# Mamba selective-scan block with layer norms and a gated feed-forward

A Trainium2 kernel in Tile, and a series of changes to it. Each change is traced through the code, then its result is given.

`front` normalises a 512-token block, projects it, runs a four-tap convolution and writes the step sizes and scan inputs to DRAM tiles. The main loop walks 16 groups of 16 channel pairs per block: `delta_mm` broadcasts step sizes into PSUM through TensorE, `exp_step` exponentiates on ScalarE, `scan_step` runs the recurrence on VectorE in `ring`, and `contract` reduces over states on TensorE. `y_half` and `back` gate the result, project it, add the residual and run the feed-forward. Apart from the first block's `front`, which runs before the loop, these generators are advanced by `dense_step`, mostly between scan steps under a credit. `tc.manual_schedule()` keeps the instruction order of the code, tile dependencies order the engines, and tags with a fixed number of buffers supply the slots.

## The inputs

The reference program's inputs, by name, type and shape:

~~~text
L0_attn_x: float32 [4, 2048, 256]
L0_attn_ln_w: float32 [256]
L0_attn_ln_b: float32 [256]
L0_attn_W_in: float32 [256, 1024]
L0_attn_conv_w: float32 [512, 1, 4]
L0_attn_conv_b: float32 [512]
L0_attn_W_xproj: float32 [512, 144]
L0_attn_W_dt: float32 [16, 512]
L0_attn_b_dt: float32 [512]
L0_attn_A_log: float32 [512, 64]
L0_attn_D: float32 [512]
L0_attn_W_out: float32 [512, 256]
L0_ffn_w_gate: int32 [768, 256]
L0_ffn_w_up: int32 [768, 256]
L0_ffn_w_down: int32 [256, 768]
~~~

## The kernel

This version passes the check below.

~~~python
import numpy as np
from contextlib import ExitStack
import concourse.bass as bass
import concourse.tile as tile
import concourse.bacc as _bacc
from concourse import mybir
from concourse.bass_utils import run_bass_kernel_spmd
from concourse.masks import make_identity
from concourse._compat import with_exitstack
F32 = mybir.dt.float32
BF16 = mybir.dt.bfloat16
I32 = mybir.dt.int32
AF = mybir.ActivationFunctionType
ALU = mybir.AluOpType
PSUM = bass.MemoryType.PSUM
DRAM = bass.MemoryType.DRAM
P = 128
T = 512
DM = 256
DI = 512
NS = 64
HID = 768
EPS = 1e-5
NSLOT = 6
EXP_LN = "natural_log_exp_and_others"
DVE_PAIRS = 3
LA = 3
C_AT = [0, 0] + [round(64 * k / 15) for k in range(1, 16)] + [64] * 16
EVAC_AT = [10, 18]
EXT_AT = 20
LOAD_AT = [15, 2, 5, 8]
RATE = 450
CLUSTER_AT = (12, 13)
def layout_constants():
    sel = np.zeros((128, 4, 128), np.float32)
    for j in range(4):
        for s in range(3):
            for d in range(2):
                for p in range(4):
                    sel[j * 32 + s * 8 + d * 4 + p, p, d * 64 : (d + 1) * 64] = 1.0
    ext = np.zeros((128, 8, 32), np.float32)
    perm = np.zeros((128, 128), np.float32)
    for cg in range(4):
        for i in range(2):
            for t in range(8):
                for d in range(2):
                    c = (t % 2) * 16 + d * 8 + cg * 2 + i
                    ext[cg * 32 + i * 16 + 2 * t + d, t, c] = 1.0
                    perm[(t // 2) * 32 + c, d * 64 + (cg * 2 + i) * 8 + t] = 1.0
    return sel, ext, perm
@with_exitstack
def mamba_ffn_kernel(
    ctx: ExitStack,
    tc: tile.TileContext,
    x, ln_w, ln_b, W_in, conv_w, conv_b, W_xproj, W_dt, b_dt, A_log, Dp, W_out,
    w_gate, w_up, w_down, sel, ext, perm, out,
):
    nc = tc.nc
    B, L, _ = x.shape
    NQ = L // T
    ctx.enter_context(tc.manual_schedule())
    cp = ctx.enter_context(tc.tile_pool(name="cp", bufs=1))
    wk = ctx.enter_context(tc.tile_pool(name="wk", bufs=1))
    pd = ctx.enter_context(tc.tile_pool(name="pd", bufs=2, space=PSUM))
    pe = ctx.enter_context(tc.tile_pool(name="pe", bufs=4, space=PSUM))
    pc = ctx.enter_context(tc.tile_pool(name="pc", bufs=2, space=PSUM))
    dr = ctx.enter_context(tc.tile_pool(name="dr", bufs=2, space=DRAM))
    held = [0]
    def done():
        held[0] -= 1
    def dense_ps(name):
        held[0] += 1
        return pd.tile([P, T], F32, tag="dense", name=name)
    def w8(name):
        return wk.tile([P, 4, T], F32, tag="w8", name=name, bufs=2)
    def w4(name):
        return wk.tile([P, 2, T], F32, tag="w4", name=name, bufs=3)
    def w2(name):
        return wk.tile([P, T], F32, tag="w2", name=name, bufs=4)
    def w1(name):
        return wk.tile([P, T], BF16, tag="w1", name=name, bufs=3)
    def small(name, n):
        return wk.tile([P, n], F32, tag="sm%d" % n, name=name, bufs=4)
    nc.scalar.preload_act_table_set(EXP_LN)
    ident = cp.tile([P, P], F32, tag="ident", name="ident")
    make_identity(nc, ident)
    eps = cp.tile([P, 1], F32, tag="eps", name="eps")
    nc.vector.memset(eps, EPS)
    ring = cp.tile([P, NSLOT, 8, T], F32, tag="ring", name="ring")
    win = cp.tile([P, 2, 2 * DI], F32, tag="win", name="win")
    nc.sync.dma_start(win, W_in.rearrange("(k p) n -> p k n", p=P))
    wx = cp.tile([P, 4, 16], F32, tag="wx", name="wx")
    wxp = cp.tile([P, 4, 32], F32, tag="wxp", name="wxp")
    wbc = cp.tile([P, 4, 128], F32, tag="wbc", name="wbc")
    wxv = W_xproj.rearrange("(k p) n -> p k n", p=P)
    nc.sync.dma_start(wx, wxv[:, :, 0:16])
    nc.sync.dma_start(wbc, wxv[:, :, 16:144])
    nc.vector.memset(wxp, 0.0)
    nc.vector.tensor_copy(wxp[:, :, 0:16], wx)
    wdt = cp.tile([P, DI], F32, tag="wdt", name="wdt")
    nc.vector.memset(wdt, 0.0)
    for k in range(4):
        nc.sync.dma_start(wdt[32 * k : 32 * k + 16, :], W_dt)
    wout = cp.tile([P, 4, DM], F32, tag="wout", name="wout")
    nc.sync.dma_start(wout, W_out.rearrange("(k p) n -> p k n", p=P))
    cw = cp.tile([P, 4, 4], F32, tag="cw", name="cw")
    nc.sync.dma_start(cw, conv_w.rearrange("(k p) o t -> p k (o t)", p=P))
    cb = cp.tile([P, 4], F32, tag="cb", name="cb")
    nc.sync.dma_start(cb, conv_b.rearrange("(k p) -> p k", p=P))
    bdt = cp.tile([P, 4], F32, tag="bdt", name="bdt")
    nc.sync.dma_start(bdt, b_dt.rearrange("(k p) -> p k", p=P))
    dd = cp.tile([P, 4], F32, tag="dd", name="dd")
    nc.sync.dma_start(dd, Dp.rearrange("(k p) -> p k", p=P))
    lnw = cp.tile([P, 2], F32, tag="lnw", name="lnw")
    nc.sync.dma_start(lnw, ln_w.rearrange("(k p) -> p k", p=P))
    lnb = cp.tile([P, 2], F32, tag="lnb", name="lnb")
    nc.sync.dma_start(lnb, ln_b.rearrange("(k p) -> p k", p=P))
    selb = cp.tile([P, 4, P], BF16, tag="selb", name="selb")
    st = w2("selst")
    nc.sync.dma_start(st, sel.rearrange("k p m -> k (p m)"))
    nc.vector.tensor_copy(selb.rearrange("k p m -> k (p m)"), st)
    exs = cp.tile([P, 8, 32], F32, tag="exs", name="exs")
    nc.sync.dma_start(exs, ext)
    prm = cp.tile([P, P], F32, tag="prm", name="prm")
    nc.sync.dma_start(prm, perm)
    a2 = cp.tile([P, 2, P], F32, tag="a2", name="a2")
    al = w2("al")[:, 0:256]
    alv = al.rearrange("p (d j n) -> p j d n", d=2, j=2)
    nc.sync.dma_start(
        al.rearrange("p (k n) -> p k n", k=4), A_log.rearrange("(k p) n -> p k n", p=P)
    )
    al2 = w2("al2")[:, 0:256]
    al2v = al2.rearrange("p (j d n) -> p j d n", d=2, j=2)
    nc.vector.tensor_copy(al2v, alv)
    pa = dense_ps("pa")
    for j in range(2):
        nc.tensor.transpose(pa[:, j * P : (j + 1) * P], al2[:, j * P : (j + 1) * P], ident)
    a2f = a2.rearrange("p j n -> p (j n)")
    nc.scalar.activation(a2f, pa[:, 0:256], AF.Exp)
    nc.vector.tensor_scalar(a2f, a2f, -1.0, None, ALU.mult)
    wgu = cp.tile([P, 2, 2 * HID], F32, tag="wgu", name="wgu")
    wd = cp.tile([P, 6, DM], F32, tag="wd", name="wd")
    for m, src in enumerate((w_gate, w_up)):
        for k in range(6):
            ti = wk.tile([P, DM], I32, tag="w2", name="wi%d_%d" % (m, k), bufs=4)
            nc.sync.dma_start(ti, src[k * P : (k + 1) * P, :])
            tf = w2("wf%d_%d" % (m, k))[:, 0:DM]
            nc.vector.tensor_scalar(tf, ti, 1.0 / 127.0, None, ALU.mult)
            pw = dense_ps("pw%d_%d" % (m, k))
            for c in range(2):
                nc.tensor.transpose(
                    pw[:, c * P : (c + 1) * P], tf[:, c * P : (c + 1) * P], ident
                )
            nc.scalar.copy(
                wgu[:, :, m * HID + k * P : m * HID + (k + 1) * P],
                pw[:, 0:256].rearrange("p (c m) -> p c m", c=2),
            )
    for c in range(2):
        for k3 in range(3):
            ti = wk.tile([P, DM], I32, tag="w2", name="wdi%d_%d" % (c, k3), bufs=4)
            nc.sync.dma_start(
                ti, w_down[c * P : (c + 1) * P, k3 * DM : (k3 + 1) * DM]
            )
            tf = w2("wdf%d_%d" % (c, k3))[:, 0:DM]
            nc.vector.tensor_scalar(tf, ti, 1.0 / 127.0, None, ALU.mult)
            pw = dense_ps("pwd%d_%d" % (c, k3))
            for j in range(2):
                nc.tensor.transpose(
                    pw[:, j * P : (j + 1) * P], tf[:, j * P : (j + 1) * P], ident
                )
            nc.scalar.copy(
                wd[:, k3 * 2 : k3 * 2 + 2, c * P : (c + 1) * P],
                pw[:, 0:256].rearrange("p (j m) -> p j m", j=2),
            )
    cz = cp.tile([P, 64, 32], F32, tag="cz", name="cz")
    nc.vector.memset(cz.rearrange("p a b -> p (a b)"), 0.0)
    carry = cp.tile([P, 256], F32, tag="carry", name="carry")
    ctail = cp.tile([P, 4, 3], F32, tag="ctail", name="ctail")
    def layer_stats(src, name):
        mv = wk.tile([P, 4, 2], F32, tag="mv", name="mv" + name, bufs=2)
        for s in range(4):
            st = wk.tile([P, 6], F32, tag="bst", name="st%s%d" % (name, s), bufs=4)
            nc.vector.bn_stats(st, src[:, s, :])
            nc.vector.bn_aggr(mv[:, s, :], st)
            if s == 1:
                yield
        ve = small("ve" + name, 4)
        nc.vector.tensor_scalar(ve, mv[:, :, 1], EPS, None, ALU.add)
        yield
        yield
        return mv, ve
    def layer_scale(stats, name):
        mv, ve = stats
        rs = small("rs" + name, 4)
        nc.scalar.activation(rs, ve, AF.Ln)
        nc.scalar.activation(rs, rs, AF.Exp, scale=-0.5)
        yield
        yield
        t = small("nt" + name, 4)
        nc.vector.tensor_tensor(t, rs, rs, ALU.mult)
        nc.vector.scalar_tensor_tensor(t, t, -0.5, ve, ALU.mult, ALU.mult)
        nc.vector.scalar_tensor_tensor(rs, t, 1.5, rs, ALU.add, ALU.mult)
        nm = small("nm" + name, 4)
        nc.vector.scalar_tensor_tensor(nm, mv[:, :, 0], -1.0, rs, ALU.mult, ALU.mult)
        return rs, nm
    def as_tok(t):
        return t.rearrange("p a t -> p (a t)").rearrange("p (s c) -> p s c", s=4)
    def normalise(dst, src, sc):
        rs, nm = sc
        for s in range(4):
            nc.scalar.activation(
                dst[:, s, :], src[:, s, :], AF.Identity, bias=nm[:, s : s + 1], scale=rs[:, s : s + 1]
            )
            if s == 1:
                yield
        yield
    def stream(jobs):
        pend = None
        for mms, ev in jobs:
            ps = None
            for f, cost in mms:
                if pend:
                    pend[0](pend[1])
                    done()
                    pend = None
                ps = f(ps)
                yield cost
            pend = (ev, ps)
        pend[0](pend[1])
        done()
        yield
    def transposes(src, c, name):
        def f(ps):
            ps = dense_ps("pt%s_%d" % (name, c))
            for s in range(4):
                nc.tensor.transpose(ps[:, s * P : (s + 1) * P], src[:, s, c * P : (c + 1) * P], ident)
            return ps
        return [(f, 440)]
    def project(w, o, xT, name):
        def piece(c):
            def f(ps):
                if c == 0:
                    ps = dense_ps(name)
                nc.tensor.matmul(ps, w[:, c, o : o + P], xT[:, c, :], start=(c == 0), stop=(c == 1))
                return ps
            return f
        return [(piece(0), 860), (piece(1), 860)]
    def front(F):
        nm_, b, q = F["nm"], F["b"], F["q"]
        xt = as_tok(w4("x" + nm_))
        tok = x[b, q * T : (q + 1) * T, :].rearrange("(s p) c -> p s c", p=P)
        nc.sync.dma_start(xt, tok)
        for _ in range(8):
            yield
        mv = yield from layer_stats(xt, "a" + nm_)
        sc = yield from layer_scale(mv, "a" + nm_)
        xn = as_tok(w4("xn" + nm_))
        yield from normalise(xn, xt, sc)
        mv = yield from layer_stats(xn, "b" + nm_)
        sc = yield from layer_scale(mv, "b" + nm_)
        nc.vector.tensor_tensor(xt, xt, xn, ALU.add)
        rsum = dr.tile([P, 4, DM], F32, tag="rsum", name="rsum" + nm_)
        nc.sync.dma_start(rsum, xt)
        yield
        yield from normalise(xn, xn, sc)
        xnT = w4("xnT" + nm_)
        def ev_t(c):
            def ev(ps):
                nc.scalar.activation(
                    xnT[:, c, :], ps, AF.Identity, bias=lnb[:, c : c + 1], scale=lnw[:, c : c + 1]
                )
            return ev
        yield from stream([(transposes(xn, c, "f" + nm_), ev_t(c)) for c in range(2)])
        u = w8("u" + nm_)
        xis = {}
        def conv(k):
            xi = xis.pop(k)
            for j in range(3):
                nc.vector.scalar_tensor_tensor(
                    u[:, k, :], xi[:, j : j + T], cw[:, k, j : j + 1], u[:, k, :], ALU.mult, ALU.add
                )
            nc.vector.tensor_copy(ctail[:, k, :], xi[:, T : T + 3])
        def halo(k):
            if k not in xis:
                xi = wk.tile([P, T + 3], F32, tag="xi", name="xi%s_%d" % (nm_, k), bufs=2)
                xis[k] = xi
                if q == 0:
                    nc.vector.memset(xi[:, 0:3], 0.0)
                else:
                    nc.vector.tensor_copy(xi[:, 0:3], ctail[:, k, :])
            return xis[k]
        halo(0)
        def ev_x(k):
            def ev(ps):
                xi = halo(k)
                nc.scalar.copy(xi[:, 3 : T + 3], ps)
                nc.scalar.activation(
                    u[:, k, :], ps, AF.Identity, bias=cb[:, k : k + 1], scale=cw[:, k, 3:4]
                )
                if k:
                    conv(k - 1)
                if k < 3:
                    halo(k + 1)
            return ev
        szs = []
        def ev_z(k):
            def ev(ps):
                if k == 0:
                    conv(3)
                if k % 2 == 0:
                    szs.append(w4("sz%s_%d" % (nm_, k)))
                nc.scalar.copy(szs[k // 2][:, k % 2, :], ps)
            return ev
        jobs = [(project(win, k * P, xnT, "pi%s_%d" % (nm_, k)), ev_x(k)) for k in range(4)]
        jobs += [(project(win, DI + k * P, xnT, "pz%s_%d" % (nm_, k)), ev_z(k)) for k in range(4)]
        yield from stream(jobs)
        yield -1
        nc.scalar.activation(u, u, AF.Silu)
        for h in range(2):
            nc.scalar.activation(szs[h], szs[h], AF.Silu)
        nc.scalar.preload_act_table_set(EXP_LN)
        yield
        szd = dr.tile([P, 4, T], F32, tag="szd", name="szd" + nm_)
        qd = dr.tile([P, 4, T], F32, tag="qd", name="qd" + nm_)
        b2 = wk.tile([P, T], F32, tag="b2", name="b2" + nm_, bufs=2)
        c2 = wk.tile([P, T], F32, tag="c2", name="c2" + nm_, bufs=1)
        dtr = w2("dtr" + nm_)
        def mm_bc(k):
            def f(ps):
                if k == 0:
                    ps = dense_ps("pb" + nm_)
                nc.tensor.matmul(ps, wbc[:, k, :], u[:, k, :], start=(k == 0), stop=(k == 3))
                return ps
            return f
        def ev_bc(ps):
            nc.scalar.copy(b2[0:64, :], ps[0:64, :])
            nc.scalar.copy(c2[64:128, :], ps[64:128, :])
            nc.sync.dma_start(b2[64:128, :], b2[0:64, :])
            nc.sync.dma_start(c2[0:64, :], c2[64:128, :])
        def mm_dt(ps):
            ps = dense_ps("pdt" + nm_)
            for k in range(4):
                nc.tensor.matmul(
                    ps[32 * k : 32 * k + 32, :], wxp[:, k, :], u[:, k, :], start=True, stop=True
                )
            return ps
        def ev_dt(ps):
            nc.scalar.copy(dtr, ps)
        yield from stream(
            [([(mm_dt, 940)], ev_dt), ([(mm_bc(k), 860) for k in range(4)], ev_bc)]
        )
        F.update(b2=b2, c2=c2, dusc=[], dsc=[])
        for n, k in enumerate((0, 2, 1, 3)):
            if n % 2 == 0:
                dusc = dr.tile([2, P, T], F32, tag="dusc%d" % (n // 2), name="dusc%s_%d" % (nm_, n))
                dsc = dr.tile([3, 2, P, T], BF16, tag="dsc%d" % (n // 2), name="dsc%s_%d" % (nm_, n))
            pv = dense_ps("pv%s_%d" % (nm_, k))
            nc.tensor.matmul(pv, wdt[:, k * P : (k + 1) * P], dtr, start=True, stop=True)
            yield 860
            e = w2("e%s_%d" % (nm_, k))
            nc.scalar.activation(e, pv, AF.Abs, bias=bdt[:, k : k + 1])
            r = w2("r%s_%d" % (nm_, k))
            nc.scalar.activation(r, pv, AF.Relu, bias=bdt[:, k : k + 1])
            done()
            nc.scalar.activation(e, e, AF.Exp, scale=-1.0)
            yield
            yield
            w = w2("w%s_%d" % (nm_, k))
            nc.vector.tensor_scalar(w, e, 1.0, None, ALU.add)
            nc.vector.scalar_tensor_tensor(e, w, -1.0, e, ALU.add, ALU.subtract)
            yield
            yield
            nc.scalar.activation(w, w, AF.Ln)
            yield
            nc.vector.tensor_tensor(w, w, e, ALU.subtract)
            nc.vector.tensor_tensor(r, r, w, ALU.add)
            nc.vector.tensor_tensor(w, r, u[:, k, :], ALU.mult)
            nc.sync.dma_start(dusc[n % 2], w)
            yield
            yield
            hi = w1("hi%s_%d" % (nm_, k))
            nc.scalar.copy(hi, r)
            yield
            nc.vector.tensor_tensor(e, r, hi, ALU.subtract)
            yield
            yield
            mid = w1("mid%s_%d" % (nm_, k))
            nc.scalar.copy(mid, e)
            yield
            lo = w1("lo%s_%d" % (nm_, k))
            nc.vector.tensor_tensor(lo, e, mid, ALU.subtract)
            for i, part in enumerate((hi, mid, lo)):
                nc.sync.dma_start(dsc[i, n % 2], part)
            if n % 2 == 1:
                F["dusc"].append(dusc)
                F["dsc"].append(dsc)
        for k in range(4):
            qq = w2("qq%s_%d" % (nm_, k))
            nc.vector.scalar_tensor_tensor(
                qq, u[:, k, :], dd[:, k : k + 1], szs[k // 2][:, k % 2, :], ALU.mult, ALU.mult
            )
            nc.sync.dma_start(qd[:, k, :], qq)
            if k % 2 == 1:
                nc.sync.dma_start(szd[:, k - 1 : k + 1, :], szs[k // 2])
            yield
        F.update(rsum=rsum, szd=szd, qd=qd)
    def y_half(F, hf):
        nm_ = F["nm"]
        if hf == 0:
            F["y2"] = w8("y2" + nm_)
        y2 = F["y2"]
        for rh in range(2):
            py = dense_ps("py%s_%d_%d" % (nm_, hf, rh))
            for r in range(4):
                nc.tensor.matmul(
                    py[:, r * P : (r + 1) * P], F["yt"][:, rh * 4 + r, :], prm, start=True, stop=True
                )
            yv = y2.rearrange("p (d h) t -> p d h t", d=2)[:, :, hf, rh * 256 : (rh + 1) * 256]
            yv4 = yv.rearrange("p d (r t) -> p d r t", r=4)
            ld = []
            for w, d_ in enumerate((F["szd"], F["qd"])):
                t_ = wk.tile([P, T], F32, tag="yl", name="yl%s_%d_%d_%d" % (nm_, hf, rh, w), bufs=2)
                nc.sync.dma_start(
                    t_.rearrange("p (d t) -> p d t", d=2),
                    d_.rearrange("p (d h) t -> p d h t", d=2)[:, :, hf, rh * 256 : (rh + 1) * 256],
                )
                ld.append(t_)
            for n in range(6):
                yield 150
            nc.vector.tensor_tensor(
                yv4,
                py.rearrange("p (r d t) -> p d r t", r=4, d=2),
                ld[0].rearrange("p (d r t) -> p d r t", d=2, r=4),
                ALU.mult,
            )
            done()
            nc.vector.tensor_tensor(yv, yv, ld[1].rearrange("p (d t) -> p d t", d=2), ALU.add)
    def back(F):
        nm_ = F["nm"]
        y2 = F["y2"]
        x1 = as_tok(w4("x1" + nm_))
        nc.sync.dma_start(x1, F["rsum"])
        def mm_tok(w, src, h, s2, k0, k1, kn, name):
            def f(ps):
                if s2 == 0 and k0 == 0:
                    ps = dense_ps(name)
                s = h * 2 + s2
                for k in range(k0, k1):
                    nc.tensor.matmul(
                        ps[:, s2 * DM : (s2 + 1) * DM],
                        src(k)[:, s * P : (s + 1) * P],
                        w[:, k, :],
                        start=(k == 0),
                        stop=(k == kn - 1),
                    )
                return ps
            return (f, 430 * (k1 - k0))
        def ev_add(h):
            def ev(ps):
                xv = x1[:, h * 2 : h * 2 + 2, :]
                nc.vector.tensor_tensor(xv, xv, ps.rearrange("p (s c) -> p s c", s=2), ALU.add)
            return ev
        yield from stream(
            [
                (
                    [
                        mm_tok(wout, lambda k: y2[:, k, :], h, s2, k0, k0 + 2, 4, "po%s_%d" % (nm_, h))
                        for s2 in range(2)
                        for k0 in (0, 2)
                    ],
                    ev_add(h),
                )
                for h in range(2)
            ]
        )
        mv = yield from layer_stats(x1, "c" + nm_)
        sc = yield from layer_scale(mv, "c" + nm_)
        xn = as_tok(w4("x1n" + nm_))
        yield from normalise(xn, x1, sc)
        xT = w4("x1T" + nm_)
        def ev_t(c):
            def ev(ps):
                nc.scalar.copy(xT[:, c, :], ps)
            return ev
        yield from stream([(transposes(xn, c, "b" + nm_), ev_t(c)) for c in range(2)])
        hma = w8("hma" + nm_)
        hmb = w4("hmb" + nm_)
        hms = [hma[:, k, :] for k in range(4)] + [hmb[:, k, :] for k in range(2)]
        def ev_g(k):
            def ev(ps):
                nc.scalar.copy(hms[k], ps)
            return ev
        def ev_u(k):
            def ev(ps):
                nc.vector.tensor_tensor(hms[k], hms[k], ps, ALU.mult)
            return ev
        yield from stream(
            [(project(wgu, k * P, xT, "pg%s_%d" % (nm_, k)), ev_g(k)) for k in range(6)]
        )
        yield -1
        nc.scalar.activation(hma, hma, AF.Silu)
        nc.scalar.activation(hmb, hmb, AF.Silu)
        nc.scalar.preload_act_table_set(EXP_LN)
        yield from stream(
            [(project(wgu, HID + k * P, xT, "pu%s_%d" % (nm_, k)), ev_u(k)) for k in range(6)]
        )
        yield from stream(
            [
                (
                    [
                        mm_tok(wd, lambda k: hms[k], h, s2, k0, k0 + 2, 6, "pf%s_%d" % (nm_, h))
                        for s2 in range(2)
                        for k0 in (0, 2, 4)
                    ],
                    ev_add(h),
                )
                for h in range(2)
            ]
        )
        tok = out[F["b"], F["q"] * T : (F["q"] + 1) * T, :].rearrange("(s p) c -> p s c", p=P)
        nc.sync.dma_start(tok, x1)
        yield
    def fill_cz(F):
        c2v = F["c2"].rearrange("p (k i t) -> p k i t", i=2, t=8)
        czv = cz.rearrange("p (k i) (j t d) -> p k i j t d", i=2, j=2, d=2)
        for d in range(2):
            for i in range(2):
                nc.vector.tensor_copy(
                    czv[d * 64 : (d + 1) * 64, :, i, i, :, d],
                    c2v[d * 64 : (d + 1) * 64, :, i, :],
                )
    seq = []
    for b in range(B):
        for q in range(NQ):
            seq.append({"nm": "%d_%d" % (b, q), "b": b, "q": q})
    NG = len(seq) * 16
    groups = {}
    mdone = set()
    def place(G):
        F, g = seq[G // 16], G % 16
        s0 = (2 * G) % NSLOT
        return F, g, s0
    def load_delta(G):
        F, g, s0 = place(G)
        stk = wk.tile([P, T], BF16, tag="stk", name="stk%d" % G, bufs=2)
        h, r = g // 8, (g % 8) * 16
        for j in range(4):
            nc.sync.dma_start(
                stk[32 * j : 32 * j + 24, :], F["dsc"][h][:, :, r + 4 * j : r + 4 * j + 4, :]
            )
        groups[G] = stk
    def load_du(G, a):
        F, g, s0 = place(G)
        h, r = g // 8, (g % 8) * 16 + a
        src = F["dusc"][h][:, r : r + 4, :].rearrange("d p t -> d (p t)")
        nc.sync.dma_start(
            ring[:, s0 + a // 8, a % 8 : a % 8 + 4, :].rearrange("p a t -> p (a t)"),
            src[:, None, :].to_broadcast([2, 64, 4 * T]),
        )
    def load_group(G):
        load_delta(G)
        for a in range(0, 16, 4):
            load_du(G, a)
    def mult_once(G, k, eng):
        if G < NG and (G, k) not in mdone:
            mdone.add((G, k))
            a0, a1 = ((0, DVE_PAIRS), (DVE_PAIRS, 4), (4, 8), (8, 12), (12, 16))[k]
            mult(G, eng, a0, a1)
    def mult(G, eng, a0, a1):
        F, g, s0 = place(G)
        a = a0
        while a < a1:
            m = min(4 - a % 4, a1 - a)
            v = ring[:, s0 + a // 8, a % 8 : a % 8 + m, :]
            eng.tensor_tensor(v, v, F["b2"][:, None, :].to_broadcast([P, m, T]), ALU.mult)
            a += m
    aps = {}
    def delta_mm(i):
        G, p = i // 16, i % 16
        if G >= NG:
            return
        pp = pe.tile([P, T], F32, tag="exp", name="pp%d" % i)
        r = 32 * (p // 4)
        nc.tensor.matmul(
            pp, selb[r : r + 24, p % 4, :], groups[G][r : r + 24, :], start=True, stop=True
        )
        aps[i] = pp
    def exp_step(i):
        G, p = i // 16, i % 16
        if G >= NG:
            return
        idx = (G % 16) * 16 + p
        nc.scalar.activation(aps[i], aps[i], AF.Exp, scale=a2f[:, idx : idx + 1])
    def scan_step(i):
        G, p = i // 16, i % 16
        F, g, s0 = place(G)
        idx = g * 16 + p
        v = ring[:, s0 + p // 8, p % 8, :]
        init = 0.0 if F["q"] == 0 else carry[:, idx : idx + 1]
        nc.vector.tensor_tensor_scan(v, aps.pop(i), v, init, ALU.mult, ALU.add)
    def carry_out(G):
        F, g, s0 = place(G)
        nc.vector.tensor_copy(
            carry[:, g * 16 : (g + 1) * 16].rearrange("p (s a) -> p s a", s=2),
            ring[:, s0 : s0 + 2, :, T - 1],
        )
    con = {}
    def contract(G, step):
        F, g, s0 = place(G)
        hv = ring[:, s0 : s0 + 2].rearrange("p s a t -> p (s a) t")
        if step == 0 and g == 0:
            fill_cz(F)
        for n in range(C_AT[step], C_AT[step + 1]):
            r8, k = n // 8, n % 8
            hb, r = r8 // 4, r8 % 4
            if n % 32 == 0:
                con["pm%d" % hb] = pc.tile([P, 4, P], F32, tag="pm", name="pm%d_%d" % (G, hb))
            cg, i = k % 4, k // 4
            blk = r8 * 8 + cg * 2 + i
            nc.tensor.matmul(
                con["pm%d" % hb][cg * 32 : cg * 32 + 32, r, :],
                cz[:, blk, :],
                hv[:, :, blk * 8 : blk * 8 + 8],
                start=(i == 0),
                stop=(i == 1),
            )
        if step in EVAC_AT:
            hb = EVAC_AT.index(step)
            if hb == 0:
                con["mm"] = wk.tile([P, 8, 16, 8], F32, tag="mm", name="mm%d" % G, bufs=1)
            nc.scalar.copy(
                con["mm"][:, hb * 4 : hb * 4 + 4].rearrange("p r a t -> p (r a t)"),
                con["pm%d" % hb].rearrange("p r m -> p (r m)"),
            )
        if step == EXT_AT:
            con["ext"] = (G, con["mm"])
        if step >= EXT_AT and con.get("ext", (None,))[0] == G and (held[0] <= 1 or step == 31):
            mm = con.pop("ext")[1]
            ex = dense_ps("ex%d" % G)
            con["ex"] = (G, step, ex)
            for jl in range(2):
                for jh in range(4):
                    nc.tensor.matmul(
                        ex[jh * 32 : jh * 32 + 32, 0:P],
                        exs[:, jh * 2 + jl, :],
                        mm[:, :, :, jh * 2 + jl],
                        start=(jl == 0),
                        stop=(jl == 1),
                    )
        if "ex" in con and con["ex"][0] == G and (step >= con["ex"][1] + 2 or step == 31):
            ex = con.pop("ex")[2]
            if g % 8 == 0:
                F["yt"] = wk.tile([P, 8, P], F32, tag="yt", name="yt%d" % G, bufs=1)
            nc.scalar.copy(
                F["yt"][:, :, (g % 8) * 16 : (g % 8) * 16 + 16],
                ex[:, 0:P].rearrange("p (r a) -> p r a", r=8),
            )
            done()
            if g % 8 == 7:
                urgent.append(y_half(F, g // 8))
                if g == 15:
                    work.append(back(F))
                    n = G // 16 + 2
                    if n < len(seq):
                        work.append(front(seq[n]))
    work = []
    held[0] = 0
    late = [0]
    urgent = []
    stat = [[0, 0], [0, 0]]
    on_urgent = [False]
    wait = [False]
    now = [0, 0]
    credit = [0]
    def dense_step(force=False):
        if not force:
            credit[0] = min(credit[0] + RATE, 3 * RATE)
            if credit[0] < 0:
                return
        while urgent or work:
            if not urgent:
                on_urgent[0] = False
            if urgent and (on_urgent[0] or held[0] <= 1):
                on_urgent[0] = True
                src = urgent
            else:
                src = work
            try:
                if src is work and wait[0]:
                    if not force and now[1] not in CLUSTER_AT:
                        return
                    wait[0] = False
                    mult_once(now[0] + 1, 0, nc.vector)
                    mult_once(now[0] + 1, 4, nc.vector)
                cst = next(src[0]) or 0
                if cst < 0:
                    wait[0], cst = True, 0
                credit[0] -= cst
                stat[src is urgent][0] += 1
                stat[src is urgent][1] += cst
                return
            except StopIteration:
                src.pop(0)
                on_urgent[0] = False
    for _ in front(seq[0]):
        pass
    load_group(0)
    load_group(1)
    for k in range(5):
        mult_once(0, k, nc.gpsimd)
    mult_once(1, 1, nc.gpsimd)
    for i in range(LA):
        delta_mm(i)
    exp_step(0)
    exp_step(1)
    if len(seq) > 1:
        work.append(front(seq[1]))
    for G in range(NG + 2):
        for p in range(16):
            i = G * 16 + p
            if G < NG:
                delta_mm(i + LA)
                exp_step(i + 2)
                scan_step(i)
                if p == 15:
                    carry_out(G)
            if 0 < G <= NG:
                contract(G - 1, p)
            if 1 < G:
                contract(G - 2, p + 16)
            if p == LOAD_AT[0] and 1 < G + 2 < NG:
                if (G + 2) % 16 == 0:
                    while not seq[(G + 2) // 16].get("dsc"):
                        late[0] += 1
                        dense_step(True)
                load_delta(G + 2)
                load_du(G + 2, 0)
                mult_once(G + 2, 1, nc.gpsimd)
            if p in LOAD_AT[1:] and G + 1 < NG:
                k = LOAD_AT.index(p)
                if G > 0:
                    load_du(G + 1, 4 * k)
                if k < 3:
                    mult_once(G + 1, 1 + k, nc.gpsimd)
            if p == 14:
                mult_once(G + 1, 4, nc.gpsimd)
                mult_once(G + 1, 0, nc.vector)
            now[0], now[1] = G, p
            dense_step()
    while urgent or work:
        dense_step(True)
    print("late", late, stat)
def kernel(
    L0_attn_x, L0_attn_ln_w, L0_attn_ln_b, L0_attn_W_in, L0_attn_conv_w, L0_attn_conv_b,
    L0_attn_W_xproj, L0_attn_W_dt, L0_attn_b_dt, L0_attn_A_log, L0_attn_D, L0_attn_W_out,
    L0_ffn_w_gate, L0_ffn_w_up, L0_ffn_w_down,
):
    arrays = [
        L0_attn_x, L0_attn_ln_w, L0_attn_ln_b, L0_attn_W_in, L0_attn_conv_w, L0_attn_conv_b,
        L0_attn_W_xproj, L0_attn_W_dt, L0_attn_b_dt, L0_attn_A_log, L0_attn_D, L0_attn_W_out,
        L0_ffn_w_gate, L0_ffn_w_up, L0_ffn_w_down,
    ]
    arrays = [np.ascontiguousarray(a) for a in arrays] + list(layout_constants())
    nc = _bacc.Bacc("TRN2", target_bir_lowering=False, num_devices=1)
    aps = []
    ins = {}
    for i, a in enumerate(arrays):
        name = "in%d" % i
        aps.append(
            nc.dram_tensor(name, a.shape, mybir.dt.from_np(a.dtype), kind="ExternalInput").ap()
        )
        ins[name] = a
    o = nc.dram_tensor("out", L0_attn_x.shape, F32, kind="ExternalOutput").ap()
    with tile.TileContext(nc) as tc:
        mamba_ffn_kernel(tc, *aps, o)
    r = run_bass_kernel_spmd(nc, [ins], core_ids=[0])
    return r.results[0]["out"]
~~~

## The check

Each version is built for the chip and then run in the instruction-level simulator with its race detector on. The run must end, and the outputs must be finite and agree with the reference within bounds. A version can fail by a data race (a PSUM bank conflict among them), a semaphore race, a deadlock, NaN or inf, wrong values, a read of memory that it has not written, or a refusal by the build. The simulator fills memory that was never written with NaN and refuses most reads of bytes that still belong to an earlier tile. Tile gives a tile its slot at its first write; tiles of one tag take their slots in the order in which the code first writes them, while other ready work may be reordered; a deadlock over slots is found when the kernel is built.

## Change 1, to the kernel above

~~~diff
--- before.py
+++ after.py
@@ -293,6 +293,8 @@
         def ev_x(k):
             def ev(ps):
                 xi = halo(k)
+                if k < 3:
+                    halo(k + 1)
                 nc.scalar.copy(xi[:, 3 : T + 3], ps)
                 nc.scalar.activation(
                     u[:, k, :], ps, AF.Identity, bias=cb[:, k : k + 1], scale=cw[:, k, 3:4]
@@ -542,7 +544,7 @@
         return F, g, s0
     def load_delta(G):
         F, g, s0 = place(G)
-        stk = wk.tile([P, T], BF16, tag="stk", name="stk%d" % G, bufs=2)
+        stk = wk.tile([P, T], BF16, tag="stk", name="stk%d" % G, bufs=3)
         h, r = g // 8, (g % 8) * 16
         for j in range(4):
             nc.sync.dma_start(
~~~

The change adds a call of `halo(k + 1)` at the head of `ev_x`, ahead of `conv(k - 1)`, and raises the `stk` tag from two buffers to three. Two things are to be checked: whether the first write of the next `xi` tile can get one of two slots while `conv(k - 1)` is still to be issued, and whether the SBUF pools fit with a third `stk` buffer.

`halo(0)` takes the first `xi` slot before the stream, and with the new call `ev_x(0)` writes tile 1 into the second. `ev_x(1)` then runs `halo(2)`, whose `nc.vector.memset(xi[:, 0:3], 0.0)` needs a third slot of two, while tile 0 is released only by `conv(0)`, written below it on the same engine under `tc.manual_schedule()`. That circle is a fault, but instructions get slots only when `tile.TileContext(nc)` exits. The pools close earlier, with the exit stack of `mamba_ffn_kernel`.

Per partition `cp` takes 147,520 bytes: `ring` 98,304, `wgu` 12,288, `win` and `cz` 8,192 each, `wd` 6,144, `wout` 4,096 and 10,304 of smaller tiles. `wk` takes `w8` 16,384, `w4` 12,288, `w2` 8,192, `xi` 4,160, `b2`, `yl`, `mm` and `yt` 4,096 each, `w1` and the new `stk` 3,072 each, `c2` 2,048 and 320 of statistics: 65,920.

The SBUF page of the Trainium skill leaves 224 − 16 = 208 KiB, 212,992 bytes. The two pools need 213,440, so `wk` does not fit.

Verdict: the build refuses it.

Result: the version was refused by the build.

~~~text
ValueError: Not enough space for pool "wk" with 64.375 kb per partition, max_allocated=0 in MemoryType.SB. There was 63.78125 kb per partition left
  Pool allocated at kernel.py:63
  line 777, in kernel: mamba_ffn_kernel(tc, *aps, o)
~~~

## Change 2, to the kernel above

~~~diff
--- before.py
+++ after.py
@@ -32,12 +32,11 @@
 RATE = 450
 CLUSTER_AT = (12, 13)
 def layout_constants():
-    sel = np.zeros((128, 4, 128), np.float32)
-    for j in range(4):
-        for s in range(3):
-            for d in range(2):
-                for p in range(4):
-                    sel[j * 32 + s * 8 + d * 4 + p, p, d * 64 : (d + 1) * 64] = 1.0
+    sel = np.zeros((96, 16, 128), np.float32)
+    for s in range(3):
+        for d in range(2):
+            for p in range(16):
+                sel[s * 32 + d * 16 + p, p, d * 64 : (d + 1) * 64] = 1.0
     ext = np.zeros((128, 8, 32), np.float32)
     perm = np.zeros((128, 128), np.float32)
     for cg in range(4):
@@ -78,7 +77,7 @@
     def w2(name):
         return wk.tile([P, T], F32, tag="w2", name=name, bufs=4)
     def w1(name):
-        return wk.tile([P, T], BF16, tag="w1", name=name, bufs=3)
+        return wk.tile([P, T], BF16, tag="w1", name=name, bufs=2)
     def small(name, n):
         return wk.tile([P, n], F32, tag="sm%d" % n, name=name, bufs=4)
     nc.scalar.preload_act_table_set(EXP_LN)
@@ -89,7 +88,7 @@
     ring = cp.tile([P, NSLOT, 8, T], F32, tag="ring", name="ring")
     win = cp.tile([P, 2, 2 * DI], F32, tag="win", name="win")
     nc.sync.dma_start(win, W_in.rearrange("(k p) n -> p k n", p=P))
-    wx = cp.tile([P, 4, 16], F32, tag="wx", name="wx")
+    wx = w2("wx")[:, 0:64].rearrange("p (k n) -> p k n", k=4)
     wxp = cp.tile([P, 4, 32], F32, tag="wxp", name="wxp")
     wbc = cp.tile([P, 4, 128], F32, tag="wbc", name="wbc")
     wxv = W_xproj.rearrange("(k p) n -> p k n", p=P)
@@ -115,10 +114,14 @@
     nc.sync.dma_start(lnw, ln_w.rearrange("(k p) -> p k", p=P))
     lnb = cp.tile([P, 2], F32, tag="lnb", name="lnb")
     nc.sync.dma_start(lnb, ln_b.rearrange("(k p) -> p k", p=P))
-    selb = cp.tile([P, 4, P], BF16, tag="selb", name="selb")
-    st = w2("selst")
-    nc.sync.dma_start(st, sel.rearrange("k p m -> k (p m)"))
-    nc.vector.tensor_copy(selb.rearrange("k p m -> k (p m)"), st)
+    selb = cp.tile([96, 16, P], BF16, tag="selb", name="selb")
+    sv = sel.rearrange("k p m -> k (p m)")
+    for h in range(4):
+        st = w2("selst%d" % h)
+        nc.sync.dma_start(st[0:96, :], sv[:, h * T : (h + 1) * T])
+        nc.vector.tensor_copy(
+            selb.rearrange("k p m -> k (p m)")[:, h * T : (h + 1) * T], st[0:96, :]
+        )
     exs = cp.tile([P, 8, 32], F32, tag="exs", name="exs")
     nc.sync.dma_start(exs, ext)
     prm = cp.tile([P, P], F32, tag="prm", name="prm")
@@ -323,7 +326,7 @@
         szd = dr.tile([P, 4, T], F32, tag="szd", name="szd" + nm_)
         qd = dr.tile([P, 4, T], F32, tag="qd", name="qd" + nm_)
         b2 = wk.tile([P, T], F32, tag="b2", name="b2" + nm_, bufs=2)
-        c2 = wk.tile([P, T], F32, tag="c2", name="c2" + nm_, bufs=1)
+        csc = dr.tile([64, T], F32, tag="csc", name="csc" + nm_)
         dtr = w2("dtr" + nm_)
         def mm_bc(k):
             def f(ps):
@@ -334,9 +337,10 @@
             return f
         def ev_bc(ps):
             nc.scalar.copy(b2[0:64, :], ps[0:64, :])
-            nc.scalar.copy(c2[64:128, :], ps[64:128, :])
+            ct = w2("ct" + nm_)
+            nc.scalar.copy(ct[64:128, :], ps[64:128, :])
             nc.sync.dma_start(b2[64:128, :], b2[0:64, :])
-            nc.sync.dma_start(c2[0:64, :], c2[64:128, :])
+            nc.sync.dma_start(csc, ct[64:128, :])
         def mm_dt(ps):
             ps = dense_ps("pdt" + nm_)
             for k in range(4):
@@ -349,7 +353,7 @@
         yield from stream(
             [([(mm_dt, 940)], ev_dt), ([(mm_bc(k), 860) for k in range(4)], ev_bc)]
         )
-        F.update(b2=b2, c2=c2, dusc=[], dsc=[])
+        F.update(b2=b2, csc=csc, dusc=[], dsc=[])
         for n, k in enumerate((0, 2, 1, 3)):
             if n % 2 == 0:
                 dusc = dr.tile([2, P, T], F32, tag="dusc%d" % (n // 2), name="dusc%s_%d" % (nm_, n))
@@ -387,7 +391,7 @@
             mid = w1("mid%s_%d" % (nm_, k))
             nc.scalar.copy(mid, e)
             yield
-            lo = w1("lo%s_%d" % (nm_, k))
+            lo = wk.tile([P, T], BF16, tag="w2", name="lo%s_%d" % (nm_, k), bufs=4)
             nc.vector.tensor_tensor(lo, e, mid, ALU.subtract)
             for i, part in enumerate((hi, mid, lo)):
                 nc.sync.dma_start(dsc[i, n % 2], part)
@@ -529,6 +533,9 @@
                     czv[d * 64 : (d + 1) * 64, :, i, i, :, d],
                     c2v[d * 64 : (d + 1) * 64, :, i, :],
                 )
+    def load_c(F):
+        F["c2"] = wk.tile([P, T], F32, tag="yl", name="c2" + F["nm"], bufs=2)
+        nc.sync.dma_start(F["c2"], F["csc"][None].to_broadcast([2, 64, T]))
     seq = []
     for b in range(B):
         for q in range(NQ):
@@ -542,12 +549,9 @@
         return F, g, s0
     def load_delta(G):
         F, g, s0 = place(G)
-        stk = wk.tile([P, T], BF16, tag="stk", name="stk%d" % G, bufs=2)
+        stk = wk.tile([96, T], BF16, tag="stk", name="stk%d" % G, bufs=2)
         h, r = g // 8, (g % 8) * 16
-        for j in range(4):
-            nc.sync.dma_start(
-                stk[32 * j : 32 * j + 24, :], F["dsc"][h][:, :, r + 4 * j : r + 4 * j + 4, :]
-            )
+        nc.sync.dma_start(stk, F["dsc"][h][:, :, r : r + 16, :])
         groups[G] = stk
     def load_du(G, a):
         F, g, s0 = place(G)
@@ -580,10 +584,7 @@
         if G >= NG:
             return
         pp = pe.tile([P, T], F32, tag="exp", name="pp%d" % i)
-        r = 32 * (p // 4)
-        nc.tensor.matmul(
-            pp, selb[r : r + 24, p % 4, :], groups[G][r : r + 24, :], start=True, stop=True
-        )
+        nc.tensor.matmul(pp, selb[:, p, :], groups[G], start=True, stop=True)
         aps[i] = pp
     def exp_step(i):
         G, p = i // 16, i % 16
@@ -742,6 +743,8 @@
                     load_du(G + 1, 4 * k)
                 if k < 3:
                     mult_once(G + 1, 1 + k, nc.gpsimd)
+            if p == 4 and G % 16 == 0 and G < NG:
+                load_c(seq[G // 16])
             if p == 14:
                 mult_once(G + 1, 4, nc.gpsimd)
                 mult_once(G + 1, 0, nc.vector)
@@ -749,7 +752,6 @@
             dense_step()
     while urgent or work:
         dense_step(True)
-    print("late", late, stat)
 def kernel(
     L0_attn_x, L0_attn_ln_w, L0_attn_ln_b, L0_attn_W_in, L0_attn_conv_w, L0_attn_conv_b,
     L0_attn_W_xproj, L0_attn_W_dt, L0_attn_b_dt, L0_attn_A_log, L0_attn_D, L0_attn_W_out,
~~~

The change feeds `delta_mm` from a 96-row `stk` with a wider `selb`, routes `c2` through DRAM tile `csc` into the `yl` tag, and moves `wx` and `lo` to `w2`. Two things are to be checked: whether each `selb` row matches the part, half and pair at that `stk` row, and whether `load_c` fills `c2` after `csc` is written and before `fill_cz`, without exhausting the `yl` slots.

The new `sel` sets row `s * 32 + d * 16 + p` of column block `p` to 1.0 for outputs `d * 64 : (d + 1) * 64`. `load_delta` copies `F["dsc"][h][:, :, r : r + 16, :]`, 3 parts by 2 halves by 16 channels, so that row of `stk` is part `s` of half `d`, channel `r + p`. With `selb[:, p, :]`, `delta_mm` sums the three parts of one channel per half, and all 96 rows are written.

`ev_bc` writes `csc` before `dsc` gains its first entry, and the `while not` loop forces that entry by group 16m − 2. `load_c` follows at group 16m, step 4, its read of `csc` being a tracked dependency; `fill_cz` follows at group 16m + 1, step 0.

For the preceding block, `y_half` for half 0 is queued during group 16m − 7 and needs 13 calls, 12 of them costing 150, against a `RATE` of 450, so it ends before group 16m. Half 1 is queued from step 6 of group 16m + 1, after `fill_cz`. Thus `c2` holds one of two `yl` slots alone. `lo` is first written after the last reads of `r` and `w`, whose `w2` slots serve it. The wider `selb` costs 3,072 more bytes per partition, and the third `w1` buffer (1,024), the `c2` tag (2,048) and `wx` (256) give back more than that.

Verdict: it passes the check.

Result: the version passed the check.

## Change 3, on top of change 2

~~~diff
--- before.py
+++ after.py
@@ -24,13 +24,13 @@
 NSLOT = 6
 EXP_LN = "natural_log_exp_and_others"
 DVE_PAIRS = 3
-LA = 3
+LA = 2
 C_AT = [0, 0] + [round(64 * k / 15) for k in range(1, 16)] + [64] * 16
 EVAC_AT = [10, 18]
 EXT_AT = 20
 LOAD_AT = [15, 2, 5, 8]
 RATE = 450
-CLUSTER_AT = (12, 13)
+CLUSTER_AT = (9, 10, 11)
 def layout_constants():
     sel = np.zeros((96, 16, 128), np.float32)
     for s in range(3):
@@ -61,8 +61,9 @@
     cp = ctx.enter_context(tc.tile_pool(name="cp", bufs=1))
     wk = ctx.enter_context(tc.tile_pool(name="wk", bufs=1))
     pd = ctx.enter_context(tc.tile_pool(name="pd", bufs=2, space=PSUM))
-    pe = ctx.enter_context(tc.tile_pool(name="pe", bufs=4, space=PSUM))
+    pe = ctx.enter_context(tc.tile_pool(name="pe", bufs=3, space=PSUM))
     pc = ctx.enter_context(tc.tile_pool(name="pc", bufs=2, space=PSUM))
+    px = ctx.enter_context(tc.tile_pool(name="px", bufs=1, space=PSUM))
     dr = ctx.enter_context(tc.tile_pool(name="dr", bufs=2, space=DRAM))
     held = [0]
     def done():
~~~

The change lowers `LA` to 2 and the `pe` pool to three buffers, declares a one-buffer PSUM pool `px`, and moves `CLUSTER_AT` to steps 9 to 11. Two things are to be checked: whether `load_du` has been issued for every `ring` row that the earlier `mult_once` calls read, and whether three `exp` slots cover all `pp` tiles live between `delta_mm` and `scan_step`.

In group G, `dense_step` may call `mult_once(now[0] + 1, 0, nc.vector)` and `mult_once(now[0] + 1, 4, nc.vector)` from step 9. Piece 0 covers rows 0 to 2, and `load_du(G + 2, 0)` at step 15 of the previous group brought rows 0 to 3. Piece 4 covers rows 12 to 15; `LOAD_AT` is `[15, 2, 5, 8]`, so their `load_du(G + 1, 4 * k)` with k = 3 stands at step 8. For group 1, `load_group(1)` brought all 16 rows. Each multiply follows its load in the code and waits for it as a tracked dependency, and `mdone` keeps the calls at step 14 from multiplying again.

The prologue runs `delta_mm` for 0 and 1 and `exp_step` for the same two. Step i then writes tile i + 2, exponentiates it and scans tile i. When tile i + 2 is first written, tiles i and i + 1 are live, and tile i − 1 had its last reader in the previous step: three tiles, three slots. Each is one 2 KiB bank, and the buffers of `pd`, `pe` and `pc` take 2 + 3 + 2 of the eight banks of PSUM, which leaves one for `px`, a pool from which no tile is taken.

Verdict: it passes the check.

Result: the version passed the check.

## Change 4, to the kernel above

~~~diff
--- before.py
+++ after.py
@@ -293,14 +293,14 @@
         def ev_x(k):
             def ev(ps):
                 xi = halo(k)
+                if k < 3:
+                    halo(k + 1)
                 nc.scalar.copy(xi[:, 3 : T + 3], ps)
                 nc.scalar.activation(
                     u[:, k, :], ps, AF.Identity, bias=cb[:, k : k + 1], scale=cw[:, k, 3:4]
                 )
                 if k:
                     conv(k - 1)
-                if k < 3:
-                    halo(k + 1)
             return ev
         szs = []
         def ev_z(k):
@@ -542,7 +542,7 @@
         return F, g, s0
     def load_delta(G):
         F, g, s0 = place(G)
-        stk = wk.tile([P, T], BF16, tag="stk", name="stk%d" % G, bufs=2)
+        stk = wk.tile([P, T], BF16, tag="stk", name="stk%d" % G, bufs=3)
         h, r = g // 8, (g % 8) * 16
         for j in range(4):
             nc.sync.dma_start(
~~~

The change moves the `halo(k + 1)` call in `ev_x` from after `conv(k - 1)` to right after `halo(k)`, and gives the `stk` tag a third buffer. Two things are to be checked: whether the SBUF pools still fit with the extra `stk` buffer, and whether tile `k + 1` of `xi` can get a slot before `conv(k - 1)` has released its own.

Per partition `cp` sums to 147,520 bytes: `ring` 98,304, `wgu` 12,288, `win` 8,192, `cz` 8,192, `wd` 6,144, `wout` 4,096 and 10,304 of smaller tiles. `wk` sums to 64,896 with two `stk` buffers: `w8` 16,384, `w4` 12,288, `w2` 8,192, `xi` 4,160, four tags of 4,096 (`b2`, `yl`, `mm`, `yt`), `w1` 3,072, `c2` and `stk` 2,048 each and 320 of statistics. The SBUF page of the Trainium skill puts the usable size at 224 − 16 = 208 KiB, 212,992 bytes, so at most 576 are free. A `[P, T]` BF16 buffer takes 1,024, so `wk` cannot be placed.

The `xi` order is a second fault. `ev_x(1)` now reaches `halo(2)` before `conv(0)`, with tiles 0 and 1 in both slots. Its vector memset waits for tile 0, which only `conv(0)`, behind it on VectorE, releases.

The space is met first: the pools close with the exit stack inside `mamba_ffn_kernel`, while instructions are scheduled onto slots when `tile.TileContext(nc)` exits.

Verdict: the build refuses it.

Result: the version was refused by the build.

~~~text
ValueError: Not enough space for pool "wk" with 64.375 kb per partition, max_allocated=0 in MemoryType.SB. There was 63.78125 kb per partition left
  Pool allocated at kernel.py:63
  line 775, in kernel: mamba_ffn_kernel(tc, *aps, o)
~~~

## Change 5, to the kernel above

~~~diff
--- before.py
+++ after.py
@@ -299,8 +299,6 @@
                 )
                 if k:
                     conv(k - 1)
-                if k < 3:
-                    halo(k + 1)
             return ev
         szs = []
         def ev_z(k):
~~~

The change removes the early `halo(k + 1)` call from `ev_x`, so each `xi` tile after the first is created by `halo(k)` at the head of its own evacuation. Two things are to be checked: whether `conv(k)` finds all columns of its `xi` tile written, with `ctail[:, k, :]` read before it is overwritten, and whether `conv(k - 2)` precedes the reuse of its `xi` slot by `halo(k)`.

An `xi` tile has T + 3 = 515 columns. `halo(k)` writes columns 0 to 2, and the next line of `ev_x(k)`, `nc.scalar.copy(xi[:, 3 : T + 3], ps)`, writes 3 to 514. `conv(k)` reads `xi[:, j : j + T]` for j = 0 to 2 and then `xi[:, T : T + 3]`, all inside that range, and it is called in `ev_x(k + 1)` or, for k = 3, in `ev_z(0)`. Both writes precede it and are tracked dependencies. Where `q` is not 0, `halo(k)` reads `ctail[:, k, :]` in `ev_x(k)`, or before the stream for k = 0, and `conv(k)` overwrites it in the evacuation after `ev_x(k)` on the same engine, so the previous block's columns are used first.

Tile k needs the slot of tile k − 2. `ev_x(k - 1)` ends with `conv(k - 2)`, the last reader of that tile, and `halo(k)` opens `ev_x(k)`. On VectorE the first write of tile k therefore stands behind the instructions that free its slot. Only tiles k − 1 and k are live then, two tiles for `bufs=2`. After `ev_x(3)` has run `conv(2)`, `ev_z(0)` runs `conv(3)`, which frees the last tile before the next block's `halo(0)`.

Verdict: it passes the check.

Result: the version passed the check.

## Change 6, on top of change 2

~~~diff
--- before.py
+++ after.py
@@ -23,7 +23,7 @@
 EPS = 1e-5
 NSLOT = 6
 EXP_LN = "natural_log_exp_and_others"
-DVE_PAIRS = 3
+DVE_PAIRS = 2
 LA = 3
 C_AT = [0, 0] + [round(64 * k / 15) for k in range(1, 16)] + [64] * 16
 EVAC_AT = [10, 18]
@@ -77,7 +77,7 @@
     def w2(name):
         return wk.tile([P, T], F32, tag="w2", name=name, bufs=4)
     def w1(name):
-        return wk.tile([P, T], BF16, tag="w1", name=name, bufs=2)
+        return wk.tile([P, T], BF16, tag="w1", name=name, bufs=3)
     def small(name, n):
         return wk.tile([P, n], F32, tag="sm%d" % n, name=name, bufs=4)
     nc.scalar.preload_act_table_set(EXP_LN)
@@ -88,7 +88,7 @@
     ring = cp.tile([P, NSLOT, 8, T], F32, tag="ring", name="ring")
     win = cp.tile([P, 2, 2 * DI], F32, tag="win", name="win")
     nc.sync.dma_start(win, W_in.rearrange("(k p) n -> p k n", p=P))
-    wx = w2("wx")[:, 0:64].rearrange("p (k n) -> p k n", k=4)
+    wx = cp.tile([P, 4, 16], F32, tag="wx", name="wx")
     wxp = cp.tile([P, 4, 32], F32, tag="wxp", name="wxp")
     wbc = cp.tile([P, 4, 128], F32, tag="wbc", name="wbc")
     wxv = W_xproj.rearrange("(k p) n -> p k n", p=P)
@@ -187,13 +187,10 @@
             nc.vector.bn_aggr(mv[:, s, :], st)
             if s == 1:
                 yield
+        return mv
+    def layer_scale(mv, name):
         ve = small("ve" + name, 4)
         nc.vector.tensor_scalar(ve, mv[:, :, 1], EPS, None, ALU.add)
-        yield
-        yield
-        return mv, ve
-    def layer_scale(stats, name):
-        mv, ve = stats
         rs = small("rs" + name, 4)
         nc.scalar.activation(rs, ve, AF.Ln)
         nc.scalar.activation(rs, rs, AF.Exp, scale=-0.5)
~~~

The change sets `DVE_PAIRS` to 2, gives `w1` three buffers, returns `wx` to the `cp` pool, and computes `ve` in `layer_scale` without the two yields that followed it. Two things are to be checked: whether the `mult_once` pieces still multiply every `ring` row by `b2` exactly once, and whether the SBUF pools fit with the third `w1` buffer and separate `wx` beside the wider `selb`.

With `DVE_PAIRS` at 2 the pieces of `mult_once` are (0, 2), (2, 4), (4, 8), (8, 12) and (12, 16), 16 rows in all. For a later group, piece 1 is issued at step 15 two groups ahead, pieces 2 and 3 at steps 2 and 5 of the group before it, pieces 4 and 0 by step 14. `mdone` admits each piece once, so every row is multiplied by `b2` once, before its scan.

Per partition `cp` holds `ring` 98,304 bytes, `wgu` 12,288, `win` and `cz` 8,192 each, `wd` 6,144, `wout` 4,096, the wider `selb` 4,096 and 9,280 of smaller tiles with `wx` at 256: 150,592. `wk` holds `w8` 16,384, `w4` 12,288, `w2` 8,192, `xi` 4,160, `b2`, `yl`, `mm` and `yt` 4,096 each, `w1` 3,072, `stk` 2,048 and 320 of statistics: 62,848.

The SBUF page of the Trainium skill gives 224 − 16 = 208 KiB, 212,992 bytes, which leaves `wk` at most 62,400. It is at least 448 short. In the version it starts from at most 832 were free, and the third `w1` buffer alone takes 1,024.

Verdict: the build refuses it.

Result: the version was refused by the build.

~~~text
ValueError: Not enough space for pool "wk" with 61.375 kb per partition, max_allocated=0 in MemoryType.SB. There was 60.78125 kb per partition left
  Pool allocated at kernel.py:62
  line 774, in kernel: mamba_ffn_kernel(tc, *aps, o)
~~~
